# A change to a kernel

A Trainium2 kernel in raw Bass. Each change is traced through the code before it is run; then its result is given, and at the end why.

## The inputs

The reference program's inputs, by name, type and shape:

~~~text
r_item_emb_d128: float32 [2048, 128]
r_item_id: int32 [2048]
r_likes_level: int32 [2048]
r_views_level: int32 [2048]
r_item_seq: int32 [2048, 50]
L0_rec_item_table: float32 [91718, 128]
L0_rec_cate_table: float32 [11, 128]
L0_rec_mm_w: float32 [128, 128]
L0_rec_mm_b: float32 [128]
L0_rec_mm_ln_g: float32 [128]
L0_rec_mm_ln_b: float32 [128]
L0_rec_aw1: float32 [512, 64]
L0_rec_ab1: float32 [64]
L0_rec_aw2: float32 [64, 1]
L0_rec_ab2: float32 [1]
L0_rec_se_w1: float32 [5, 2]
L0_rec_se_b1: float32 [2]
L0_rec_se_w2: float32 [2, 5]
L0_rec_se_b2: float32 [5]
L0_rec_bil_W: float32 [4, 128, 128]
L0_rec_cross_K: float32 [2, 1920, 1920]
L0_rec_cross_bias: float32 [2, 1920]
L0_rec_w1: float32 [1920, 512]
L0_rec_b1: float32 [512]
L0_rec_ln1g: float32 [512]
L0_rec_ln1b: float32 [512]
L0_rec_w2: float32 [512, 256]
L0_rec_b2: float32 [256]
L0_rec_ln2g: float32 [256]
L0_rec_ln2b: float32 [256]
L0_rec_w3: float32 [256, 1]
L0_rec_b3: float32 [1]
~~~

## The kernel

This version passes the check below. Parts that the changes do not touch are left out, as marked.

~~~python
from contextlib import ExitStack
import concourse.bass as bass
from concourse import mybir
ALU = mybir.AluOpType
ACT = mybir.ActivationFunctionType
AX = mybir.AxisListType
F32 = mybir.dt.float32
F32R = mybir.dt.float32r
I32 = mybir.dt.int32
P = 128
EMB = 128
SEQ = 50
# ... lines 13 to 19 stand in the diff
NB = TPC * P
GRP = 10
SUB = 5
NG = SEQ // GRP
KG = 5
UNITS = FEATS // KG
H1 = 512
H2 = 256
RING = 3
WRING = 5
SBUFS = 3
BANKS = 3
# ... lines 32 to 34 left out
DMA = 16
ROWS = {}
_at = 0
for _name, _n in (("mm_b", EMB), ("mm_g", EMB), ("mm_lb", EMB), ("ab1", HID), ("aw2", HID), ("b1", H1),
                  ("b2", H2), ("se_w1", 2 * FIELDS), ("se_b1", 2), ("se_w2", 2 * FIELDS), ("se_b2", FIELDS),
# ... lines 40 to 46 left out
for _name, _n in (("g1", 4), ("lb1", 4), ("g2", 2), ("lb2", 2), ("w3", 2), ("cb", 2 * FEATS), ("ab1t", 1), ("aw2h", 2)):
# ... lines 48 to 50 left out
BLOCKS = 2 * FEATS * UNITS
STREAM = BLOCKS + FEATS
STEPS = 2 * FEATS
# ... lines 54 to 58 left out
class Step:
    def __init__(self, chunk, k):
        self.chunk, self.k = chunk, k
        self.layer, self.n = (None, None) if chunk is None else divmod(k, FEATS)
        self.grp = self.open = self.summed = None
        self.fetch = self.aim = self.swing = self.share = self.neg = None
        self.fold = self.gate = self.lift = self.pair = None
        self.fc = TILES[chunk - 1] if chunk else 0
def make_plan():
    lead = 3
    open_steps = lead + NG * TILES[0] + 5
# ... lines 70 to 73 left out
    for j in range(TILES[0]):
        where.append([lead + NG * j + g for g in range(NG)])
    for c in range(1, CHUNKS):
        at = open_steps + STEPS * (c - 1)
        where += [[at + k for k in ks] for ks in GROUP_STEPS[TILES[c]]]
    for t, ks in enumerate(where):
        for g, k in enumerate(ks):
            plan[k].grp = plan[k + 1].open = plan[k + 2].summed = (t, g)
        s, last = ks[0], ks[-1]
        plan[s - 3].aim = plan[s - 2].swing = plan[s - 1].share = plan[s].neg = t
        plan[max(s - 5, 0)].fetch = t
        plan[last + 2].fold = plan[last + 3].gate = plan[last + 4].lift = plan[last + 5].pair = t
        if t >= SBUFS:
            assert max(s - 5, 0) > where[t - SBUFS][-1] + 4
    return plan[:open_steps], [plan[open_steps + STEPS * c:open_steps + STEPS * (c + 1)] for c in range(CHUNKS)]
def load_order():
    order = [("w", 0), ("w", 1)]
    for c in range(CHUNKS):
        if c:
            order.append(("r", c, FEATS - 1))
        for b in range(STREAM):
            w = c * STREAM + b
            if w + 2 < CHUNKS * STREAM:
                order.append(("w", w + 2))
            k = b - BLOCKS
            if k > 0 and c + 1 < CHUNKS:
                order.append(("r", c + 1, k - 1))
    return order
def link(eng, sem, ins):
    ins.then_inc(sem, 1)
    eng.wait_ge(sem, 1).then_inc(sem, -1)
def build(nc, idx_d, table_d, cate_d, embT_d, rows_d, cols_d, mmw_d, aw1_d, bil_d, kx_d, w1_d, w2_d, out_d, ntiles):
    assert sum(TILES) == ntiles
# ... lines 107 to 112 stand in the diff
            return ctx.enter_context(nc.semaphore(name))
        dnn_d = nc.dram_tensor("dnn_scratch", (FEATS, P, ntiles, P), F32, kind="Internal").ap()
        img_d = nc.dram_tensor("img_scratch", (ntiles, P, EMB), F32, kind="Internal").ap()
        xps = ps("xps", [P, BANKS + 1, 512])
        FCB = BANKS
        mps = xps[:, FCB, :]
        aps = ps("aps", [P, 2 * 512])
        tps = aps[:, 0:SUB * P]
        gps = aps[:, SUB * P:(SUB + 1) * P]
# ... lines 122 to 135 stand in the diff
        eT = sb("eT", [P, 2, SUB * P])
        teT = sb("teT", [P, 2, SUB * P])
        hidT = sb("hidT", [P, SUB * P])
        idx_all = sb("idx_all", [P, ntiles, SEQ + 3], I32)
        S = sb("S", [P, SBUFS, FIELDS, EMB])
        tT = sb("tT", [P, 2, P])
# ... lines 142 to 151 left out
        cb = tiny[:, 0:2]
# ... lines 153 to 166 left out
        se10 = sb("se10", [P, 2 * FIELDS])
        dn = sb("dn", [P, TPC * H1 // P, P])
        h1 = dn[:].rearrange("p f b -> p (f b)").rearrange("p (t n) -> p t n", t=TPC)
        def h1_T(j):
            return h1[:, j, :].rearrange("p (k b) -> p k b", b=P)
        def h2(j):
            return h1[:, j, 0:H2]
        def pairs(T):
            return [range(2 * q, min(2 * q + 2, T)) for q in range((T + 1) // 2)]
        def g2T(js, k):
            return h1[:, js[0]:js[-1] + 1, H2 + k * P:H2 + (k + 1) * P]
# ... lines 178 to 185 left out
        bil = sb("bil", [P, 4, EMB])
        w2 = sb("w2", [P, H1 // P, H2])
        aw1 = xnew[:, 0:4 * HID].rearrange("p (q n) -> p q n", q=4)
# ... lines 189 to 196 left out
        def col(name, k, n=1):
            a, _ = COLS[name]
            return cols[:, a + k:a + k + n]
# ... lines 200 to 214 left out
        dve_done = sem("dve_done")
        raw_landed = [sem(f"raw_landed{i}") for i in range(WRING)]
        w_free = sem("w_free")
        r_free = sem("r_free")
        split_free = sem("split_free")
# ... lines 220 to 232 stand in the diff
        tp_ready = sem("tp_ready")
        tp_free = sem("tp_free")
        eT_ready = sem("eT_ready")
        eT_free = sem("eT_free")
        te_ready = sem("te_ready")
# ... lines 238 to 242 left out
        sum_done = sem("sum_done")
        scaled = sem("scaled")
# ... lines 245 to 259 left out
        dn_full = sem("dn_full")
# ... lines 261 to 273 left out
        order = load_order()
        raw_slot = {item: i % WRING for i, item in enumerate(order)}
        TOTAL = CHUNKS * STREAM
        def width(w):
            return KG * P if w % STREAM < BLOCKS else H1
        def split_slot(w):
# ... lines 280 to 285 stand in the diff
        @block.sync
        def _(sp):
            sp.dma_start(idx_all[:], idx_d).then_inc(idx_in, DMA)
            sp.dma_start(dn[:].rearrange("p f b -> p (f b)"), embT_d).then_inc(img_in, DMA)
            sp.dma_start(mmw, mmw_d).then_inc(img_in, DMA)
            sp.dma_start(img_rows.rearrange("p q n -> p (q n)"), rows_d[:, 0:IMG_ROWS]).then_inc(img_in, DMA)
            sp.dma_start(rows[:], rows_d[:, IMG_ROWS:NROWS]).then_inc(consts_in, DMA)
            sp.dma_start(cols[:], cols_d).then_inc(consts_in, DMA)
            sp.dma_start(aw1, aw1_d.rearrange("(q p) n -> p q n", p=P)).then_inc(consts_in, DMA)
            sp.dma_start(bil[:], bil_d.rearrange("i d e -> d i e")).then_inc(late_in, DMA)
# ... lines 296 to 304 stand in the diff
                    src = kx_d[b] if b < BLOCKS else w1_d[(b - BLOCKS) * P:(b - BLOCKS + 1) * P, :]
                    sp.dma_start(raw[:, slot, 0:width(item[1])], src).then_inc(raw_landed[slot], DMA)
                else:
                    c, k = item[1:]
                    if k == 0:
                        sp.wait_ge(dnn_stored, DMA * (BASE[c] + TILES[c] - TILES[0]))
                    src = dnn_d[k, :, BASE[c]:BASE[c] + TILES[c], :].rearrange("p t b -> p (t b)")
                    sp.dma_start(raw[:, slot, 0:span(c)], src).then_inc(raw_landed[slot], DMA)
            sp.wait_ge(res_ready, 1).then_inc(res_ready, -1)
            sp.dma_start(out_d, tgt[0:ntiles, :]).then_inc(out_stored, DMA)
            sp.wait_ge(out_stored, DMA)
        @block.gpsimd
        def _(pool):
# ... lines 318 to 321 left out
            pool.wait_ge(idx_in, DMA)
            def gather(dst, table, t, s, landed):
# ... lines 324 to 326 left out
                ).then_inc(landed, DMA)
# ... lines 328 to 343 left out
        def _(pe):
            mm = nc.tensor.matmul
            def images():
                pe.wait_ge(img_in, 3 * DMA)
                for t in range(ntiles):
                    last = mm(xps[:, t // 4, (t % 4) * P:(t % 4 + 1) * P], dn[:, t, :], mmw, start=True, stop=True)
                last.then_inc(img_mm, 1)
            def transposes(t, g, u, swing=False):
                if u == 0:
                    pe.wait_ge(e_landed[g], (t + 1) * (DMA * GRP))
                pe.wait_ge(tp_free, 1).then_inc(tp_free, -1)
                for s in range(SUB):
                    last = nc.tensor.transpose(tps[:, s * P:(s + 1) * P], e_sub(g, u, s), ident[:])
                if swing:
                    pe.wait_ge(tgt_ready, 1).then_inc(tgt_ready, -1)
                    last = nc.tensor.transpose(gps, tgt[:], ident[:])
                last.then_inc(tp_ready, 1)
# ... lines 361 to 364 left out
            def hidden():
                pe.wait_ge(te_ready, 2).then_inc(te_ready, -2)
                for a, b in ((0, 512), (512, SUB * P)):
                    if a:
                        pe.wait_ge(hscore_free, 1).then_inc(hscore_free, -1)
                    for u in range(2):
                        last = mm(hsum[u * HID:(u + 1) * HID, a:b], A12[:], eT[:, u, a:b], start=True, stop=False)
                    if b == SUB * P:
                        last.then_inc(eT_free, 2)
                    for u in range(2):
                        last = mm(hsum[u * HID:(u + 1) * HID, a:b], A3[:], teT[:, u, a:b], start=False, stop=True)
                last.then_inc(h_ready, 1)
            def score():
                pe.wait_ge(hid_ready, 1).then_inc(hid_ready, -1)
                for s in range(SUB):
                    last = mm(hscore[:, 2 * s:2 * s + 2], hidT[:, s * P:(s + 1) * P], col("aw2h", 0, 2), start=True, stop=True)
                last.then_inc(score_ready, 1)
            def head_share(t):
# ... lines 383 to 385 left out
                mm(mps[:, P:2 * P], A02[:], tT[:, par, :], start=True, stop=True)
                mm(mps[:, 2 * P:2 * P + 1], tT[:, par, :], avec[:], start=True, stop=True).then_inc(m_ready, 1)
            def tail_turn(t):
                pe.wait_ge(se_ready, 1).then_inc(se_ready, -1)
                pe.wait_ge(tp_free, 1).then_inc(tp_free, -1)
# ... lines 391 to 403 stand in the diff
                if kg == 0:
                    pe.wait_ge(bank_free, 1).then_inc(bank_free, -1)
                w = c * STREAM + (layer * FEATS + n) * UNITS + kg
                low = raw_slot["w", w]
                pe.wait_ge(w_ready, 1).then_inc(w_ready, -1)
                for i in range(KG):
                    k = kg * KG + i
                    if n == 0:
                        pe.wait_ge(x_ready, 1).then_inc(x_ready, -1)
                    wh, wl = Wh[:, kg, i * P:(i + 1) * P], Wl[:, low, i * P:(i + 1) * P]
                    m0 = mm(out, wh, Xh[:, k, 0:nb], start=(k == 0), stop=False)
                    m1 = mm(out, wh, Xl[:, k, 0:nb], start=False, stop=False)
# ... lines 416 to 428 stand in the diff
                for k in range(FEATS):
                    pe.wait_ge(w_ready, 1).then_inc(w_ready, -1)
                    pe.wait_ge(x_ready, 1).then_inc(x_ready, -1)
                    s, low = k % RING, raw_slot["w", c * STREAM + BLOCKS + k]
                    for b in tiles:
                        if k == 0 and b < BANKS:
                            pe.wait_ge(bank_free, 1).then_inc(bank_free, -1)
                        elif k == 0:
                            pe.wait_ge(bank4_free, 1).then_inc(bank4_free, -1)
                        out = xps[:, b, :]
                        xh, xl = X0h[:, k, b * P:(b + 1) * P], X0l[:, k, b * P:(b + 1) * P]
                        m0 = mm(out, xh, Wh[:, s, 0:H1], start=(k == 0), stop=False)
                        m1 = mm(out, xh, Wl[:, low, 0:H1], start=False, stop=False)
                        m2 = mm(out, xl, Wh[:, s, 0:H1], start=False, stop=(k == FEATS - 1))
                        if b == 0:
                            m0.then_inc(split_free, 1)
                            if c + 1 < CHUNKS and k:
                                m1.then_inc(x0_free, 1)
                            if k == FEATS - 1:
                                m2.then_inc(mm_done, 1)
                        if b == 1:
                            m0.then_inc(w_free, 1)
                m2.then_inc(mm_done, 1)
                for b in range(T, BANKS):
                    pe.wait_ge(bank_free, 1).then_inc(bank_free, -1)
            def fc_turn1(j, bank=FCB):
# ... lines 455 to 457 left out
                for k in range(H1 // P):
                    last = nc.tensor.transpose(xps[:, bank, k * P:(k + 1) * P], h1[:, j, k * P:(k + 1) * P], ident[:])
                last.then_inc(fT_ready, 1)
            def fc_w2(j, bank=FCB):
# ... lines 462 to 464 left out
                for k in range(H1 // P):
                    last = mm(xps[:, bank, 0:H2], h1_T(j)[:, k, :], w2[:, k, :], start=(k == 0), stop=(k == H1 // P - 1))
                last.then_inc(fmm_ready, 1)
            def fc_turn2(js, bank=FCB):
# ... lines 469 to 471 left out
                for k in range(H2 // P):
                    for i, j in enumerate(js):
                        at = (len(js) * k + i) * P
                        last = nc.tensor.transpose(xps[:, bank, at:at + P], h2(j)[:, k * P:(k + 1) * P], ident[:])
                last.then_inc(fT_ready, 1)
            def fc_w3(T):
                pe.wait_ge(g_ready, len(pairs(T))).then_inc(g_ready, -len(pairs(T)))
                pe.wait_ge(bank4_free, 1).then_inc(bank4_free, -1)
                for j in range(T):
                    for k in range(H2 // P):
                        last = mm(mps[:, j:j + 1], g2T([j], k)[:, 0, :], col("w3", k), start=(k == 0),
                                  stop=(k == H2 // P - 1))
                last.then_inc(fmm_ready, 1)
            def opening_step(p):
                if p.open:
                    hidden()
                if p.lift is not None:
                    tail_turn(p.lift)
                if p.grp:
                    transposes(*p.grp, 0)
                    transposes(*p.grp, 1, p.swing is not None)
                elif p.swing is not None:
                    head_turn()
                if p.open:
                    score()
# ... lines 497 to 503 stand in the diff
                if T and 2 <= k < T + 2:
                    fc_turn1(k - 2)
                if T and k == T + 3:
                    fc_turn2(pairs(T)[0])
                if T > 2 and k == T + 4:
# ... lines 509 to 513 left out
                if p.lift is not None:
                    tail_turn(p.lift)
                if p.grp:
                    transposes(*p.grp, 0)
                products(p.chunk, p.layer, p.n, 1)
                if p.grp:
                    transposes(*p.grp, 1, p.swing is not None)
                elif p.swing is not None:
                    head_turn()
                products(p.chunk, p.layer, p.n, 2)
                if T and 2 <= k < T + 2:
                    fc_w2(k - 2)
# ... lines 526 to 532 stand in the diff
            pe.wait_ge(ident_ok, 1)
            pe.wait_ge(consts_ok, 1)
            for p in opening:
                if p.lift == 0:
                    pe.wait_ge(late_in, 2 * DMA)
                opening_step(p)
# ... lines 539 to 542 left out
            T = TILES[-1]
# ... lines 544 to 553 left out
            nc.tensor.transpose(xps[0:ntiles, FCB, 0:P], probs[:, :], ident[:]).then_inc(probsT_ready, 1)
        @block.scalar
        def _(act):
            af = nc.scalar.activation
            def done(ins):
                link(act, act_done, ins)
            def images():
                act.wait_ge(img_var, 1).then_inc(img_var, -1)
                af(img_sd, img_mv[:, :, 1], ACT.Sqrt, bias=eps[:]).then_inc(img_sd_ready, 1)
                act.wait_ge(img_norm, 1).then_inc(img_norm, -1)
                flat = dn[:].rearrange("p t n -> p (t n)")
                af(flat, flat, ACT.Gelu).then_inc(img_gelu, 1)
                act.wait_ge(img_gelu, 1).then_inc(img_gelu, -1)
                act.dma_start(img_d.rearrange("t p n -> p t n"), dn[:]).then_inc(img_stored, DMA)
                act.wait_ge(img_stored, DMA)
            def head_fetch(t):
                b = t % SBUFS
                act.dma_start(S[:, b, 3, :], img_d[t]).then_inc(img_landed[b], DMA)
            def copy_eT(u, swing=None):
                act.wait_ge(tp_ready, 1).then_inc(tp_ready, -1)
                act.wait_ge(eT_free, 1).then_inc(eT_free, -1)
                if swing is not None:
                    done(af(tT[:, swing % 2, :], gps, ACT.Copy))
                    act.sem_inc(tT_ready, 1)
                done(af(eT[:, u, :], tps, ACT.Copy))
                act.sem_inc(tp_free, 1)
                act.sem_inc(eT_ready, 1)
            def copy_tT(t):
                act.wait_ge(tp_ready, 1).then_inc(tp_ready, -1)
                done(af(tT[:, t % 2, :], gps, ACT.Copy))
                act.sem_inc(tp_free, 1)
                act.sem_inc(tT_ready, 1)
            def exps(g):
                act.wait_ge(sc_ready, 1).then_inc(sc_ready, -1)
                if g:
                    af(corr[:, g:g + 1], nmax[:, g - 1:g], ACT.Exp, scale=-1.0, bias=nmax[:, g:g + 1])
                done(af(pw[:], sc[:, g, :], ACT.Exp, bias=nmax[:, g:g + 1], accum_out=gsum[:, g:g + 1]))
                act.sem_inc(p_ready, 1)
            def weigh(g):
                for s in range(GRP):
                    x = e[:, g * GRP + s, :]
                    last = af(x, x, ACT.Copy, scale=pw[:, s:s + 1])
                last.then_inc(weighed, 1)
            def tail_gate():
# ... lines 598 to 630 stand in the diff
            def fc_sd(T):
                act.wait_ge(fvar_ready, 1).then_inc(fvar_ready, -1)
                af(fsd[:, 0:T], fmv[:, 0:T, 1], ACT.Sqrt, bias=eps[:]).then_inc(fsd_ready, 1)
            def fc_gelu1(j, bank=FCB):
                act.wait_ge(fT_ready, 1).then_inc(fT_ready, -1)
                for k in range(H1 // P):
                    last = af(h1_T(j)[:, k, :], xps[:, bank, k * P:(k + 1) * P], ACT.Gelu, scale=col("g1", k), bias=col("lb1", k))
                done(last)
# ... lines 639 to 641 left out
            def fc_gelu2(js, bank=FCB):
                act.wait_ge(fT_ready, 1).then_inc(fT_ready, -1)
                n = len(js)
                for k in range(H2 // P):
                    last = af(g2T(js, k), xps[:, bank, n * k * P:n * (k + 1) * P].rearrange("p (t b) -> p t b", t=n),
                              ACT.Gelu, scale=col("g2", k), bias=col("lb2", k))
                done(last)
                if bank == FCB:
# ... lines 650 to 656 stand in the diff
                    head_fetch(p.fetch)
                if p.summed:
                    exps(p.summed[1])
                    weigh(p.summed[1])
                if p.gate is not None:
                    tail_gate()
                if p.lift is not None:
                    tail_copy(p.lift)
                if p.grp:
                    copy_eT(0)
# ... lines 667 to 674 stand in the diff
                    r_hi(c, FEATS - 1)
                unit(c, 3 * k)
                if p.fetch is not None:
                    head_fetch(p.fetch)
                if p.summed:
                    exps(p.summed[1])
                    weigh(p.summed[1])
                if p.n or p.layer:
                    x_hi(*((c, p.layer, p.n - 1) if p.n else (c, 0, FEATS - 1)))
                if p.gate is not None:
                    tail_gate()
                if p.lift is not None:
                    tail_copy(p.lift)
# ... lines 688 to 696 left out
                if p.pair is not None:
                    tail_store(p.pair)
                if p.grp:
                    copy_eT(1, p.swing)
                elif p.swing is not None:
# ... lines 702 to 705 left out
            def w1_stage(c):
                for k in range(FEATS):
                    unit(c, BLOCKS + k)
                    if k == 0:
                        x_hi(c, 1, FEATS - 1)
                    if c + 1 < CHUNKS and k:
                        r_hi(c + 1, k - 1)
            act.sem_inc(S_free, SBUFS)
            act.sem_inc(tp_free, 1)
            act.sem_inc(eT_free, 2)
            act.wait_ge(consts_ok, 1).then_inc(consts_ok, -1)
# ... lines 717 to 725 stand in the diff
                w1_stage(c)
            T = TILES[-1]
            fc_sd(T)
            for j in range(T):
                fc_gelu1(j, j)
# ... lines 731 to 734 left out
            af(probs[:], logits[:], ACT.Exp, scale=-1.0).then_inc(lexp_ready, 1)
        @block.vector
        def _(dve):
            v = nc.vector
            def done(ins):
                link(dve, dve_done, ins)
            def images():
                dve.wait_ge(img_mm, 1).then_inc(img_mm, -1)
                psum = xps[:].rearrange("p k n -> p (k n)").rearrange("p (t n) -> p t n", n=EMB)
                def wide(q):
                    return img_rows[:, q:q + 1, :].to_broadcast([P, ntiles, EMB])
                done(v.tensor_tensor(dn[:], psum, wide(0), ALU.add))
                for t in range(ntiles):
                    last = v.bn_stats(img_stats[:, t, :], dn[:, t, :])
                done(last)
                for t in range(ntiles):
                    last = v.bn_aggr(img_mv[:, t, :], img_stats[:, t, :])
                last.then_inc(img_var, 1)
                dve.wait_ge(img_sd_ready, 1).then_inc(img_sd_ready, -1)
                done(v.reciprocal(img_sd, img_sd))
                for t in range(ntiles):
                    last = v.tensor_scalar(dn[:, t, :], dn[:, t, :], img_mv[:, t, 0:1], img_sd[:, t:t + 1],
                                           ALU.subtract, ALU.mult)
                done(last)
                done(v.tensor_tensor(dn[:], dn[:], wide(1), ALU.mult))
                v.tensor_tensor(dn[:], dn[:], wide(2), ALU.add).then_inc(img_norm, 1)
            def head_aim(t):
                par, b = t % 2, t % SBUFS
                dve.wait_ge(img_landed[b], (t // SBUFS + 1) * DMA)
                dve.wait_ge(feat_landed[b], (t // SBUFS + 1) * (3 * DMA))
                done(v.tensor_tensor(tgt[:], S[:, b, 2, :], S[:, b, 3, :], ALU.add))
                dve.sem_inc(tgt_ready, 1)
                done(v.tensor_scalar(keep[:, par, :], idx_all[:, t, 0:SEQ], 0.0, None, ALU.not_equal))
                done(v.tensor_scalar(mbias[:, par, :], idx_all[:, t, 0:SEQ], 0.0, MASKED, ALU.is_equal, ALU.mult))
            def head_neg(t):
                par = t % 2
                dve.wait_ge(m_ready, 1).then_inc(m_ready, -1)
                done(v.tensor_scalar(negT[:, par, :], mps[:, P:2 * P], col("ab1t", 0), -1.0, ALU.add, ALU.mult))
                done(v.tensor_scalar(cb[:, par:par + 1], mps[:, 2 * P:2 * P + 1], aconst[:], None, ALU.add))
                dve.sem_inc(bank4_free, 1)
            def times_target(t, u):
                par = t % 2
                dve.wait_ge(eT_ready, 1).then_inc(eT_ready, -1)
                v.tensor_tensor(teT[:, u, :].rearrange("p (s b) -> p s b", s=SUB), eT[:, u, :].rearrange("p (s b) -> p s b", s=SUB),
                                tT[:, par:par + 1, :].to_broadcast([P, SUB, P]), ALU.mult).then_inc(te_ready, 1)
# ... lines 780 to 784 left out
            def softmax_max(t, g):
# ... lines 786 to 788 left out
                done(v.scalar_tensor_tensor(out=sc[:, g, :], in0=hscore, scalar=cb[:, par:par + 1], in1=keep[:, par, k],
                                            op0=ALU.add, op1=ALU.mult))
                dve.sem_inc(hscore_free, 1)
                done(v.tensor_tensor(sc[:, g, :], sc[:, g, :], mbias[:, par, k], ALU.add))
                done(v.tensor_reduce(gmax[:], sc[:, g, :], AX.X, ALU.max))
                before = nmax[:, g - 1:g] if g else -LEAST
                v.tensor_scalar(nmax[:, g:g + 1], gmax[:], -1.0, before, ALU.mult, ALU.min).then_inc(sc_ready, 1)
            def softmax_sum(g):
# ... lines 797 to 799 left out
                else:
                    done(v.scalar_tensor_tensor(out=rsum[:, g:g + 1], in0=rsum[:, g - 1:g], scalar=corr[:, g:g + 1],
                                                in1=gsum[:, g:g + 1], op0=ALU.mult, op1=ALU.add))
                if g == NG - 1:
                    done(v.reciprocal(rinv[:], rsum[:, g:g + 1]))
            def history_sum(g, out, a, b, n):
                at = g * GRP
                x = e[:, at + a:at + a + n, :]
                v.tensor_tensor(x if out is None else out, x if out is None else e[:, at + a, :],
                                e[:, at + b:at + b + n, :] if out is None else e[:, at + b, :], ALU.add).then_inc(hist_done, 1)
            def history_step():
                dve.wait_ge(hist_done, 1).then_inc(hist_done, -1)
            def history_end(par, g):
                history_step()
                if g:
                    done(v.scalar_tensor_tensor(out=acc[:, par, :], in0=acc[:, par, :], scalar=corr[:, g:g + 1],
                                                in1=e[:, g * GRP, :], op0=ALU.mult, op1=ALU.add))
# ... lines 817 to 829 left out
            def tail_fold(t):
                b = t % SBUFS
                done(v.tensor_scalar(S[:, b, 4, :], acc[:, t % 2, :], rinv[:], None, ALU.mult))
                done(v.tensor_reduce(z5[:], S[:, b, :, :], AX.X, ALU.add))
                w1v = row("se_w1").rearrange("p (j f) -> p j f", j=2)
                done(v.scalar_tensor_tensor(out=se10[:].rearrange("p (j f) -> p j f", j=2),
                                            in0=z5[:].rearrange("p (o f) -> p o f", o=1).to_broadcast([P, 2, FIELDS]),
                                            scalar=1.0 / EMB, in1=w1v, op0=ALU.mult, op1=ALU.mult))
                done(v.tensor_reduce(se2[:], se10[:].rearrange("p (j f) -> p j f", j=2), AX.X, ALU.add))
                done(v.tensor_tensor(se2[:], se2[:], row("se_b1"), ALU.add))
                done(v.tensor_scalar(se2[:], se2[:], 0.0, None, ALU.max))
                w2v = row("se_w2").rearrange("p (f j) -> p f j", j=2)
                done(v.tensor_tensor(se10[:].rearrange("p (f j) -> p f j", j=2),
                                     se2[:].rearrange("p (o j) -> p o j", o=1).to_broadcast([P, FIELDS, 2]), w2v, ALU.mult))
                done(v.tensor_reduce(g5[:], se10[:].rearrange("p (f j) -> p f j", j=2), AX.X, ALU.add))
                done(v.tensor_tensor(g5[:], g5[:], row("se_b2"), ALU.add))
                dve.sem_inc(gate_ready, 1)
            def tail_gate_apply(t):
                b = t % SBUFS
                dve.wait_ge(gexp_ready, 1).then_inc(gexp_ready, -1)
                done(v.tensor_scalar(g5[:], g5[:], 1.0, None, ALU.add))
                done(v.reciprocal(g5[:], g5[:]))
# ... lines 852 to 874 stand in the diff
                v.tensor_tensor(Wl[:, rs, 0:n], raw[:, rs, 0:n], Wh[:, slot, 0:n].bitcast(F32),
                                ALU.subtract).then_inc(lo_done, 1)
            def w_out():
                dve.wait_ge(lo_done, 1).then_inc(lo_done, -1)
                dve.sem_inc(w_ready, 1)
            def r_lo(c, k):
                rs = raw_slot["r", c, k]
                dve.wait_ge(hi_done, 1).then_inc(hi_done, -1)
                done(v.tensor_tensor(X0l[:, k, 0:span(c)], raw[:, rs, 0:span(c)], X0h[:, k, 0:span(c)].bitcast(F32), ALU.subtract))
# ... lines 884 to 916 stand in the diff
                done(v.bn_aggr(fmv[:, j, :], fstats[:]))
            def fc_rstd(T):
                dve.wait_ge(fsd_ready, 1).then_inc(fsd_ready, -1)
                done(v.reciprocal(frstd[:, 0:T], fsd[:, 0:T]))
            def fc_norm(j, x):
                return v.tensor_scalar(x, x, fmv[:, j, 0:1], frstd[:, j:j + 1], ALU.subtract, ALU.mult)
# ... lines 923 to 926 left out
            def fc_bias2(j, bank=FCB):
                dve.wait_ge(fmm_ready, 1).then_inc(fmm_ready, -1)
                done(v.tensor_tensor(h2(j), xps[:, bank, 0:H2], row("b2"), ALU.add))
# ... lines 930 to 937 left out
            def fc_logits(c):
                dve.wait_ge(fmm_ready, 1).then_inc(fmm_ready, -1)
                done(v.tensor_scalar(logits[:, BASE[c]:BASE[c] + TILES[c]], mps[:, 0:TILES[c]], row("b3"), None, ALU.add))
                dve.sem_inc(bank4_free, 1)
            def h1_bias(b):
                done(v.tensor_tensor(h1[:, b, :], xps[:, b, :], row("b1"), ALU.add))
                dve.sem_inc(bank_free if b < BANKS else bank4_free, 1)
            def h1_rest(c):
                dve.wait_ge(mm_done, 1).then_inc(mm_done, -1)
                for b in range(1, TILES[c]):
                    h1_bias(b)
                if TILES[c] < BANKS:
                    dve.sem_inc(bank_free, BANKS - TILES[c])
            def opening_step(p):
                if p.neg is not None:
                    head_neg(p.neg)
                if p.summed:
                    softmax_max(*p.summed)
                if p.open:
                    hidden_max(p.open[0])
# ... lines 958 to 964 stand in the diff
                if p.gate is not None:
                    tail_gate_apply(p.gate)
                if p.fold is not None:
# ... lines 968 to 975 stand in the diff
                if c and k == 0:
                    r_lo(c, FEATS - 1)
                if prev:
                    x_sum(c, prev[2])
                if p.summed:
# ... lines 981 to 989 left out
                if p.neg is not None:
# ... lines 991 to 999 left out
                    history(*p.summed)
                unit(c, 3 * k + 1)
                if prev:
                    x_lo(*prev)
                unit_out(c, 3 * k + 1)
# ... lines 1005 to 1011 stand in the diff
                unit(c, 3 * k + 2)
                unit_out(c, 3 * k + 2)
                if p.gate is not None:
                    tail_gate_apply(p.gate)
                if p.fold is not None:
                    tail_fold(p.fold)
                if p.aim is not None:
# ... lines 1019 to 1029 left out
            def w1_stage(c):
                for k in range(FEATS):
                    if k == 0:
                        x_sum(c, FEATS - 1)
                        x_scale(c, 1, FEATS - 1)
                        x_end(c, 1, FEATS - 1)
                    if k == FEATS - 1:
                        dve.wait_ge(mm_done, 1).then_inc(mm_done, -1)
                        h1_bias(0)
                    unit(c, BLOCKS + k)
                    unit_out(c, BLOCKS + k)
                    if k == 0:
                        x_lo(c, 1, FEATS - 1)
                    if c + 1 < CHUNKS and k:
                        r_lo(c + 1, k - 1)
            dve.sem_inc(bank_free, BANKS)
# ... lines 1046 to 1048 left out
            dve.wait_ge(consts_in, (NCONST - 1) * DMA)
            done(v.tensor_tensor(A02[:, 0:HID], aw1[:, 0, :], aw1[:, 2, :], ALU.add))
            done(v.tensor_copy(A02[:, HID:2 * HID], A02[:, 0:HID]))
            part = xnew[:, 4 * HID:5 * HID]
            done(v.tensor_tensor(part, A02[:, 0:HID], row("aw2"), ALU.mult))
            done(v.tensor_reduce(avec[:], part, AX.X, ALU.add))
            done(v.tensor_tensor(part, row("ab1"), row("aw2"), ALU.mult))
            done(v.tensor_reduce(aconst[:], part, AX.X, ALU.add))
            done(v.tensor_tensor(aconst[:], aconst[:], row("ab2"), ALU.add))
            done(v.tensor_copy(A3[:], aw1[:, 3, :]))
            done(v.tensor_tensor(A12[:], aw1[:, 1, :], aw1[:, 2, :], ALU.subtract))
            done(v.tensor_scalar(col("cb", 0, FEATS), col("cb", 0, FEATS), 1.0, None, ALU.add))
            dve.sem_inc(consts_ok, 2)
            dve.wait_ge(idx_in, DMA)
# ... lines 1063 to 1072 stand in the diff
                    step(p)
                w1_stage(c)
            c, T = CHUNKS - 1, TILES[-1]
            fc_stats(0, h1[:, 0, :])
            dve.wait_ge(mm_done, 1).then_inc(mm_done, -1)
            for j in range(1, T):
                h1_bias(j)
                fc_stats(j, h1[:, j, :])
            if T < BANKS:
                dve.sem_inc(bank_free, BANKS - T)
# ... lines 1083 to 1092 left out
            done(v.tensor_scalar(probs[:], probs[:], 1.0, None, ALU.add))
# ... lines 1094 to 1096 left out
            done(v.tensor_copy(tgt[0:ntiles, :], xps[0:ntiles, FCB, 0:P]))
            dve.sem_inc(res_ready, 1)
def kernel(**inputs):
# ... lines 1100 to 1103 left out
    batch = x["r_item_seq"].shape[0]
# ... lines 1105 to 1112 left out
    cols = {"g1": x["ln1g"], "lb1": x["ln1b"], "g2": x["ln2g"], "lb2": x["ln2b"], "w3": x["w3"], "cb": x["cross_bias"],
            "ab1t": np.tile(x["ab1"], 2), "aw2h": np.concatenate([x["aw2"].reshape(-1), blank, blank, x["aw2"].reshape(-1)])}
    host = {
# ... lines 1116 to 1124 left out
        "cross_K": x["cross_K"].reshape(2, UNITS, KG, P, FEATS, P).transpose(0, 4, 1, 3, 2, 5)
                   .reshape(2 * FEATS * UNITS, P, KG * P),
# ... lines 1127 to 1131 left out
    for name, a in host.items():
        a = np.ascontiguousarray(a)
        arrays[f"in_{name}"] = a
        args.append(nc.dram_tensor(f"in_{name}", a.shape, mybir.dt.from_np(a.dtype), kind="ExternalInput").ap())
# ... lines 1136 to 1139 left out
~~~

## The check

Each version is built for the chip and then run in the instruction-level simulator with its race detector on. The run must end, and the outputs must be finite and agree with the reference within bounds. A version can fail by a data race, a semaphore race, a deadlock, NaN or inf, wrong values, a read of memory that it has not written, or a refusal by the build. The simulator fills memory that was never written with NaN and refuses most reads of bytes that still belong to an earlier tile.

## Change 1, to the kernel above

~~~diff
--- before.py
+++ after.py
@@ -13,7 +13,7 @@
 HID = 64
 FIELDS = 5
 FEATS = FIELDS + FIELDS * (FIELDS - 1) // 2
-TILES = (4, 4, 4, 4)
+TILES = (1, 3, 4, 4, 4)
 CHUNKS = len(TILES)
 BASE = tuple(sum(TILES[:c]) for c in range(CHUNKS))
 TPC = max(TILES)
@@ -107,6 +107,11 @@
     with ExitStack() as ctx:
         def sb(name, shape, dt=F32):
             return ctx.enter_context(nc.sbuf_tensor(name, shape, dt))
+        def sb_twice(name, shape, first, second):
+            at = -(-nc.sbuf_base // 32) * 32
+            buffer = sb(name, shape, first)
+            assert nc.sbuf_base == at + 4 * shape[1] * shape[2]
+            return buffer, nc.alloc_sbuf_tensor_at(name + "_too", shape, second, offset=at)
         def ps(name, shape):
             return ctx.enter_context(nc.psum_tensor(name, shape, F32))
         def sem(name):
@@ -122,14 +127,11 @@
         hps = ps("hps", [P, 2 * 512])
         hsum = hps[:, 0:SUB * P]
         hscore = hps[:, SUB * P:SUB * P + GRP]
-        X0h = sb("X0h", [P, FEATS, NB], F32R)
+        X0h, X0 = sb_twice("X0h", [P, FEATS, NB], F32R, F32)
         X0l = sb("X0l", [P, FEATS, NB], F32R)
-        X1h = sb("X1h", [P, FEATS, NB], F32R)
+        X1h, X1 = sb_twice("X1h", [P, FEATS, NB], F32R, F32)
         X1l = sb("X1l", [P, FEATS, NB], F32R)
-        raw_at = -(-nc.sbuf_base // 32) * 32
-        raw = sb("raw", [P, WRING, KG * P])
-        assert nc.sbuf_base == raw_at + 4 * WRING * KG * P
-        Wl = nc.alloc_sbuf_tensor_at("Wl", [P, WRING, KG * P], F32R, offset=raw_at)
+        raw, Wl = sb_twice("raw", [P, WRING, KG * P], F32, F32R)
         Wh = sb("Wh", [P, RING, KG * P], F32R)
         xnew = sb("xnew", [P, NB])
         e = sb("e", [P, NG * GRP, EMB])
@@ -220,13 +222,13 @@
         hi_done = sem("hi_done")
         w_ready = sem("w_ready")
         x_ready = sem("x_ready")
+        plain_done = sem("plain_done")
         x0_free = sem("x0_free")
         bank_free = sem("bank_free")
         mm_done = sem("mm_done")
         xnew_ready = sem("xnew_ready")
         xhi_done = sem("xhi_done")
         dnn_stored = sem("dnn_stored")
-        dn_free = sem("dn_free")
         feat_landed = [sem(f"feat_landed{i}") for i in range(SBUFS)]
         e_landed = [sem(f"e_landed{i}") for i in range(NG)]
         S_free = sem("S_free")
@@ -280,6 +282,12 @@
             return w % RING
         def span(c):
             return TILES[c] * P
+        def plain_x(layer, k, a, b):
+            return (X1 if layer else X0)[:, k, a:b]
+        def tail_out(t, a, b):
+            if t < TILES[0]:
+                return X0[:, a:b, t * P:(t + 1) * P]
+            return dn[:, a:b, :]
         def e_sub(g, u, s):
             return e[:, g * GRP + 2 * s + u, :]
         block = ctx.enter_context(nc.Block())
@@ -296,9 +304,12 @@
             sp.dma_start(w2[:], w2_d.rearrange("(k p) n -> p k n", p=P)).then_inc(late_in, DMA)
             for i, item in enumerate(order):
                 slot = raw_slot[item]
-                if i >= WRING and order[i - WRING][0] == "w":
+                old = order[i - WRING] if i >= WRING else ("none",)
+                if old[0] == "w" and old[1] < STREAM - 1:
+                    sp.wait_ge(plain_done, old[1] + 1)
+                elif old[0] == "w":
                     sp.wait_ge(w_free, 1).then_inc(w_free, -1)
-                elif i >= WRING:
+                elif old[0] == "r":
                     sp.wait_ge(r_free, 1).then_inc(r_free, -1)
                 if item[0] == "w":
                     c, b = divmod(item[1], STREAM)
@@ -391,13 +402,47 @@
                 for f in range(FIELDS):
                     last = nc.tensor.transpose(tps[:, f * P:(f + 1) * P], S[:, t % SBUFS, f, :], ident[:])
                 last.then_inc(tp_ready, 1)
-            def tail_bilinear():
+            def tail_bilinear(t):
                 pe.wait_ge(seT_ready, 1).then_inc(seT_ready, -1)
                 pe.wait_ge(bank4_free, 1).then_inc(bank4_free, -1)
                 for i in range(4):
-                    last = mm(mps[:, i * P:(i + 1) * P], bil[:, i, :], dn[:, i, :], start=True, stop=True)
+                    last = mm(mps[:, i * P:(i + 1) * P], bil[:, i, :], tail_out(t, i, i + 1)[:, 0, :], start=True, stop=True)
                 last.then_inc(m_ready, 1)
+            def plain_products(layer, n, kg):
+                nb, w = span(0), (layer * FEATS + n) * UNITS + kg
+                out, slot = xps[:, n % BANKS, 0:nb], raw_slot["w", w]
+                if kg == 0:
+                    pe.wait_ge(bank_free, 1).then_inc(bank_free, -1)
+                pe.wait_ge(raw_landed[slot], DMA).then_inc(raw_landed[slot], -DMA)
+                for i in range(KG):
+                    k = kg * KG + i
+                    if n == 0:
+                        pe.wait_ge(x_ready, 1).then_inc(x_ready, -1)
+                    last = mm(out, raw[:, slot, i * P:(i + 1) * P], plain_x(layer, k, 0, nb), start=(k == 0), stop=(k == FEATS - 1))
+                    if i == 0 and w:
+                        last.then_inc(plain_done, 1)
+                if kg == UNITS - 1:
+                    last.then_inc(mm_done, 1)
+            def plain_w1():
+                T = TILES[0]
+                for k in range(FEATS):
+                    slot = raw_slot["w", BLOCKS + k]
+                    pe.wait_ge(raw_landed[slot], DMA).then_inc(raw_landed[slot], -DMA)
+                    pe.wait_ge(x_ready, 1).then_inc(x_ready, -1)
+                    for j in range(T):
+                        if k == 0:
+                            pe.wait_ge(bank_free, 1).then_inc(bank_free, -1)
+                        for a, b in ((0, H1),) if k < FEATS - 1 else ((0, H2), (H2, H1)):
+                            last = mm(xps[:, j, a:b], plain_x(0, k, j * P, (j + 1) * P), raw[:, slot, a:b],
+                                      start=(k == 0), stop=(k == FEATS - 1))
+                            if j == 0 and a == 0:
+                                last.then_inc(plain_done, 1)
+                last.then_inc(mm_done, 2)
+                for j in range(T, BANKS):
+                    pe.wait_ge(bank_free, 1).then_inc(bank_free, -1)
             def products(c, layer, n, kg):
+                if c == 0:
+                    return plain_products(layer, n, kg)
                 Xh, Xl = (X0h, X0l) if layer == 0 else (X1h, X1l)
                 nb = span(c)
                 out = xps[:, n % BANKS, 0:nb]
@@ -416,13 +461,14 @@
                     m2 = mm(out, wl, Xh[:, k, 0:nb], start=False, stop=(k == FEATS - 1))
                     if i == 0:
                         m0.then_inc(split_free, 1)
-                        if c and layer == 0 and n == 0 and kg == 0:
+                        if layer == 0 and n == 0 and kg == 0:
                             m1.then_inc(x0_free, 1)
-                        if w:
-                            m2.then_inc(w_free, 1)
+                        m2.then_inc(w_free, 1)
                 if kg == UNITS - 1:
                     m2.then_inc(mm_done, 1)
             def w1_products(c):
+                if c == 0:
+                    return plain_w1()
                 T = TILES[c]
                 assert T > 1
                 tiles = [b for b in (0, 1, 3, 2) if b < T]
@@ -497,7 +543,7 @@
                 if p.share is not None:
                     head_share(p.share)
                 if p.lift is not None:
-                    tail_bilinear()
+                    tail_bilinear(p.lift)
             def step(p):
                 T, k = p.fc, p.k
                 products(p.chunk, p.layer, p.n, 0)
@@ -526,7 +572,7 @@
                 if p.share is not None:
                     head_share(p.share)
                 if p.lift is not None:
-                    tail_bilinear()
+                    tail_bilinear(p.lift)
                 if p.open:
                     score()
             images()
@@ -598,33 +644,33 @@
                 act.wait_ge(gate_ready, 1).then_inc(gate_ready, -1)
                 af(g5[:], g5[:], ACT.Exp, scale=-1.0).then_inc(gexp_ready, 1)
             def tail_copy(t):
-                if 0 < t <= TILES[0]:
-                    act.wait_ge(dn_free, 1).then_inc(dn_free, -1)
-                elif t:
+                if t > TILES[0]:
                     act.wait_ge(dnn_stored, DMA * (t - TILES[0]))
                 act.wait_ge(tp_ready, 1).then_inc(tp_ready, -1)
-                done(af(dn[:, 0:FIELDS, :].rearrange("p s b -> p (s b)"), tps, ACT.Copy))
+                done(af(tail_out(t, 0, FIELDS), tps.rearrange("p (s b) -> p s b", b=P), ACT.Copy))
                 act.sem_inc(tp_free, 1)
                 act.sem_inc(S_free, 1)
                 act.sem_inc(seT_ready, 1)
             def tail_store(t):
                 act.wait_ge(dn_full, 1).then_inc(dn_full, -1)
                 act.dma_start(dnn_d[:, :, t, :].rearrange("f p b -> p f b"), dn[:, 0:FEATS, :]).then_inc(dnn_stored, DMA)
-            def tail_hi(j):
-                act.wait_ge(dn_full, 1).then_inc(dn_full, -1)
-                af(X0h[:, :, j * P:(j + 1) * P], dn[:, 0:FEATS, :], ACT.Copy).then_inc(hi_done, 1)
             def w_hi(w):
                 rs, n = raw_slot["w", w], width(w)
                 act.wait_ge(raw_landed[rs], DMA).then_inc(raw_landed[rs], -DMA)
-                if w > 1:
+                if w > STREAM + 1:
                     act.wait_ge(split_free, 1).then_inc(split_free, -1)
                 af(Wh[:, split_slot(w), 0:n], raw[:, rs, 0:n], ACT.Copy).then_inc(hi_done, 1)
             def r_hi(c, k):
                 rs = raw_slot["r", c, k]
                 act.wait_ge(raw_landed[rs], DMA).then_inc(raw_landed[rs], -DMA)
-                act.wait_ge(x0_free, 1).then_inc(x0_free, -1)
+                if c == 1 and k < FEATS - 1:
+                    act.wait_ge(plain_done, BLOCKS + k + 1)
+                else:
+                    act.wait_ge(x0_free, 1).then_inc(x0_free, -1)
                 af(X0h[:, k, 0:span(c)], raw[:, rs, 0:span(c)], ACT.Copy).then_inc(hi_done, 1)
             def x_hi(c, layer, n):
+                if c == 0:
+                    return
                 act.wait_ge(xnew_ready, 1).then_inc(xnew_ready, -1)
                 Xh = X1h if layer == 0 else X0h
                 af(Xh[:, n, 0:span(c)], xnew[:, 0:span(c)], ACT.Copy).then_inc(xhi_done, 1)
@@ -650,7 +696,7 @@
                     act.sem_inc(bank4_free, 1)
                 act.sem_inc(g_ready, 1)
             def unit(c, b):
-                if c * STREAM + b + 2 < TOTAL:
+                if STREAM <= c * STREAM + b + 2 < TOTAL:
                     w_hi(c * STREAM + b + 2)
             def opening_step(p):
                 if p.fetch is not None:
@@ -667,8 +713,6 @@
                     copy_eT(1, p.swing)
                 elif p.swing is not None:
                     copy_tT(p.swing)
-                if p.pair is not None:
-                    tail_hi(p.pair)
             def step(p):
                 c, k, T = p.chunk, p.k, p.fc
                 if c and k == 0:
@@ -717,9 +761,6 @@
             images()
             for p in opening:
                 opening_step(p)
-                if p.k == 6:
-                    w_hi(0)
-                    w_hi(1)
             for c in range(CHUNKS):
                 for p in chunks[c]:
                     step(p)
@@ -852,23 +893,19 @@
                 done(v.tensor_tensor(S[:, b, :, :], S[:, b, :, :],
                                      g5[:].rearrange("p (f o) -> p f o", o=1).to_broadcast([P, FIELDS, EMB]), ALU.mult))
                 dve.sem_inc(se_ready, 1)
-            def tail_pairs():
+            def tail_pairs(t):
                 dve.wait_ge(m_ready, 1).then_inc(m_ready, -1)
                 at = FIELDS
                 for i in range(4):
                     n = FIELDS - 1 - i
-                    v.tensor_tensor(dn[:, at:at + n, :], dn[:, i + 1:FIELDS, :],
+                    v.tensor_tensor(tail_out(t, at, at + n), tail_out(t, i + 1, FIELDS),
                                     mps[:, i * P:(i + 1) * P].rearrange("p (o b) -> p o b", o=1).to_broadcast([P, n, P]),
                                     ALU.mult).then_inc(dve_done, 1)
                     at += n
                 dve.wait_ge(dve_done, 4).then_inc(dve_done, -4)
                 dve.sem_inc(bank4_free, 1)
-                dve.sem_inc(dn_full, 1)
-            def tail_lo(j):
-                dve.wait_ge(hi_done, 1).then_inc(hi_done, -1)
-                hi = X0h[:, :, j * P:(j + 1) * P].bitcast(F32)
-                done(v.tensor_tensor(X0l[:, :, j * P:(j + 1) * P], dn[:, 0:FEATS, :], hi, ALU.subtract))
-                dve.sem_inc(dn_free, 1)
+                if t >= TILES[0]:
+                    dve.sem_inc(dn_full, 1)
             def w_lo(w):
                 rs, slot, n = raw_slot["w", w], split_slot(w), width(w)
                 dve.wait_ge(hi_done, 1).then_inc(hi_done, -1)
@@ -884,33 +921,46 @@
                 dve.sem_inc(x_ready, 1)
                 dve.sem_inc(r_free, 1)
             def x_sum(c, n):
+                if c == 0:
+                    return
                 nb = span(c)
                 v.tensor_tensor(xnew[:, 0:nb], X0h[:, n, 0:nb].bitcast(F32), X0l[:, n, 0:nb].bitcast(F32), ALU.add).then_inc(sum_done, 1)
             def x_scale(c, layer, n):
                 nb = span(c)
-                dve.wait_ge(sum_done, 1).then_inc(sum_done, -1)
+                if c == 0:
+                    out, x0 = xnew[:, 0:nb] if layer else plain_x(1, n, 0, nb), plain_x(0, n, 0, nb)
+                else:
+                    out, x0 = xnew[:, 0:nb], xnew[:, 0:nb]
+                    dve.wait_ge(sum_done, 1).then_inc(sum_done, -1)
                 dve.wait_ge(mm_done, 1).then_inc(mm_done, -1)
-                v.scalar_tensor_tensor(out=xnew[:, 0:nb], in0=xps[:, n % BANKS, 0:nb], scalar=col("cb", layer * FEATS + n),
-                                       in1=xnew[:, 0:nb], op0=ALU.add, op1=ALU.mult).then_inc(scaled, 1)
+                v.scalar_tensor_tensor(out=out, in0=xps[:, n % BANKS, 0:nb], scalar=col("cb", layer * FEATS + n),
+                                       in1=x0, op0=ALU.add, op1=ALU.mult).then_inc(scaled, 1)
             def x_end(c, layer, n):
                 nb = span(c)
                 dve.wait_ge(scaled, 1).then_inc(scaled, -1)
                 dve.sem_inc(bank_free, 1)
+                if c == 0:
+                    if layer == 1:
+                        done(v.tensor_tensor(plain_x(0, n, 0, nb), xnew[:, 0:nb], plain_x(1, n, 0, nb), ALU.add))
+                    dve.sem_inc(x_ready, 1)
+                    return
                 if layer == 1:
                     done(v.tensor_tensor(xnew[:, 0:nb], xnew[:, 0:nb], X1h[:, n, 0:nb].bitcast(F32), ALU.add))
                     done(v.tensor_tensor(xnew[:, 0:nb], xnew[:, 0:nb], X1l[:, n, 0:nb].bitcast(F32), ALU.add))
                 dve.sem_inc(xnew_ready, 1)
             def x_lo(c, layer, n):
+                if c == 0:
+                    return
                 nb = span(c)
                 Xh, Xl = (X1h, X1l) if layer == 0 else (X0h, X0l)
                 dve.wait_ge(xhi_done, 1).then_inc(xhi_done, -1)
                 done(v.tensor_tensor(Xl[:, n, 0:nb], xnew[:, 0:nb], Xh[:, n, 0:nb].bitcast(F32), ALU.subtract))
                 dve.sem_inc(x_ready, 1)
             def unit(c, b):
-                if c * STREAM + b + 2 < TOTAL:
+                if STREAM <= c * STREAM + b + 2 < TOTAL:
                     w_lo(c * STREAM + b + 2)
             def unit_out(c, b):
-                if c * STREAM + b + 2 < TOTAL:
+                if STREAM <= c * STREAM + b + 2 < TOTAL:
                     w_out()
             def fc_stats(j, x):
                 done(v.bn_stats(fstats[:], x))
@@ -958,7 +1008,7 @@
                 if p.summed:
                     history(*p.summed)
                 if p.pair is not None:
-                    tail_pairs()
+                    tail_pairs(p.pair)
                 if p.grp:
                     times_target(p.grp[0], 0)
                     times_target(p.grp[0], 1)
@@ -968,8 +1018,6 @@
                     tail_fold(p.fold)
                 if p.aim is not None:
                     head_aim(p.aim)
-                if p.pair is not None:
-                    tail_lo(p.pair)
             def step(p):
                 c, k, T = p.chunk, p.k, p.fc
                 prev = (c, p.layer, p.n - 1) if p.n else (c, 0, FEATS - 1) if p.layer else None
@@ -1005,7 +1053,7 @@
                 if T and k == T + 5:
                     fc_logits(c - 1)
                 if p.pair is not None:
-                    tail_pairs()
+                    tail_pairs(p.pair)
                 if p.grp:
                     times_target(p.grp[0], 0)
                     times_target(p.grp[0], 1)
@@ -1063,10 +1111,6 @@
             images()
             for p in opening:
                 opening_step(p)
-                if p.k == 6:
-                    for w in range(2):
-                        w_lo(w)
-                        w_out()
             dve.sem_inc(x_ready, FEATS)
             for c in range(CHUNKS):
                 for p in chunks[c]:
~~~

### Trace

**Step 1. Inventory of hunks.**
- `TILES` (4,4,4,4) → (1,3,4,4,4): `CHUNKS`=5, `BASE`=(0,1,4,8,12), sum 16.
- `sb_twice`: F32 and F32R names for X0h/X0, X1h/X1, raw/Wl.
- Semaphores: `plain_done` added, `dn_free` removed.
- `plain_x`, `tail_out` helpers added.
- SP: slot release by `plain_done`, `w_free` or `r_free`.
- PE: `tail_bilinear(t)`, `plain_products`, `plain_w1`, conditions on `x0_free` and `w_free`.
- ACT: `tail_copy` target, `tail_hi` gone, `w_hi` threshold, `r_hi` wait, early return in `x_hi`, `unit` bound, opening `w_hi` calls gone.
- DVE: `tail_pairs(t)`, `tail_lo` gone, `x_sum`/`x_scale`/`x_end`/`x_lo` branches, `unit` bounds, opening splits gone.

**Step 2. Plan.** `open_steps` = 3+5·1+5 = 13. Tile 0 has groups at steps 3..7, fold 9, gate 10, lift 11, pair 12, all within 0..12. Tiles 1..3 run in chunk 0's steps through `GROUP_STEPS[3]`. That table's lines are left out, so its entry for 3 cannot be examined. The assert for t=3 needs s−5 > 11.

**Step 3. Aliases.** X0h takes 4·15·512 = 30720 bytes, a multiple of 32, and the assert has the form that raw had. No space is added. Does any F32R matmul read bytes last written under the F32 name? `products` for c≥1 reads X0h after `r_hi` and `r_lo`, and X1h after `x_hi`, each over `span(c)`. The F32R writer comes first in each case.

**Step 4. Tail of tile 0.** ACT writes `X0[:, 0:5, 0:128]` from `tps` viewed [P,5,128], then raises `seT_ready`. PE reads X0 and raises `m_ready`. DVE's four writes cover features 5–8, 9–11, 12–13 and 14, closed by `dve.wait_ge(dve_done, 4)`. `dve.sem_inc(x_ready, FEATS)` follows the opening, so all 15 features exist before PE's first product. `dn_full` is not raised for t=0 and ACT no longer waits on it there.

**Step 5. dn without `dn_free`.** Tile 1 is the first to write dn. Its earlier use is the image store, closed by `act.wait_ge(img_stored, DMA)` on the same engine. Tile 2 waits for 16·1, tile 3 for 16·2, tile 4 for 16·3 on `dnn_stored`, so only one store is in flight. For r(1,0), SP waits 16·(1+3−1)=48, which is three stores. Could `h1_bias(0)` overwrite dn during a store? The load of w94 is issued after that SP wait, and W1's `mm_done` needs w94, so the stores have landed.

**Step 6. `plain_done` count.** w=0 does not raise it; w=n brings it to n at its first matmul. In `plain_w1`, k gives 90+k: the split at k=14 raises it only for a==0, so the maximum is 104. The Trainium skill's TensorE page states that matmuls start and complete in program order. Therefore value w+1 means every read of block w has ended. SP's largest wait is 103+1=104, and ACT's largest for `r_hi(1,13)` is 90+14=104. Both are reachable. The semaphore has one incrementing engine and is never lowered, so its two waiting engines cannot steal tokens.

**Step 7. Ring by index.** w0..w93 are items 0..93; r(1,0) is 94, w94 is 95, and they alternate to w104 at 115, w105 at 117, w106 at 119, r(1,13) at 120, r(1,14) at 121, w107 at 122.
- Item 5 replaces w0: `plain_done` ≥ 1, which needs w1, already loaded.
- Item 98, r(1,2), replaces w93: value 94 needs w94, item 95, already issued.
- Item 99, w96, replaces r(1,0): `r_lo(1,0)` needs `plain_done` 91, available from w91.
- Item 118 replaces w103: value 104 needs w104, item 115.
- Item 120 replaces w104: needs `w_free` from w105.

Is item 120 a cycle? DVE at W1 k=14 waits `mm_done`, runs `h1_bias(0)` and raises `bank_free` before `r_lo(1,13)`. PE then opens chunk 1's block 105, whose w item is 117 and whose split was made at k=13. Its first m2 raises `w_free`, and SP continues. No cycle exists.

**Step 8. `raw_landed`.** PE lowers it by 16 before the matmuls of w<105; ACT lowers it for r items and later w items. Each next DMA on a slot follows `plain_done`, `w_free` or `r_free`, all later than the lowering. One DMA per slot is in flight.

**Step 9. Split ring.** `unit` first acts at w=105, in W1 k=13 on both ACT and DVE, before r(1,12). The `hi_done` order matches. w=105 and 106 skip `split_free`; w=107 takes block 105's token. w=108 takes block 106's token, which proves block 105 finished with slot 0. Since 105 and 90 are multiples of 3, `Wh[:, kg]` and `k % RING` name the same slots. `w_free` starts with block 105 freeing w104 and block 106 freeing w105. `w1_products` raises it at b==1, and T is 3 or 4 there.

**Step 10. `x0_free`.** For r(1,0..13) `plain_done` 91+k shows W1 block k has finished reading X0[:,k]. r(1,14) takes the token of block 105's m1, after all of `plain_w1`. Chunk 1's W1 gives 14 tokens for chunk 2, and block 210 the fifteenth. DVE's own accesses to X0[:,k] precede the `x_ready` that PE consumed.

**Step 11. Cross arithmetic.** Layer 0 writes X1[n] = (psum + cb)·X0[n], where cb already holds +1. Layer 1 writes xnew = (psum + cb)·X0[n], then X0[n] = xnew + X1[n]. Does PE still need the old X0? All layer-0 products precede the layer-1 `mm_done` that `x_scale` waits on. The `scaled` wait and `done` order xnew reuse. `x_ready` totals 15+15+15 on both sides, and `x_end(0,1,14)` precedes `r_lo(1,0)` on DVE. At layer 1, n=0, k=14, PE needs `x_end(0,0,14)`, which waits only for the preceding product's `mm_done`.

**Step 12. PSUM and legality.** Plain products are fp32 by fp32 into one bank, N=128; W1 has N=512, then two halves at k=14 without `start`, so the bits remain set. `bank_free`: PE takes 1+2 at W1, where bank 0's earlier user is n=12; DVE returns 1 from `h1_bias(0)` and 2 from `h1_rest`. `mm_done` gets 2 at the end, taken by those two waits. No matmul carries two increments. DVE's fused operation has one PSUM input and one SBUF input.

**Step 13. T=1 and T=3 in FC.** `pairs(1)` has one range, `pairs(3)` two, matching `fc_turn2` and the `T > 2` branch. T=3 ends W1 at b=2 with its own `mm_done`. Some FC dispatch lines are left out.

**Step 14. Weighing.** No printed line gives a fault. The riskiest new access is ACT's overwrite of X0h[:,k] while W1 of chunk 0 may read it, closed by `act.wait_ge(plain_done, BLOCKS + k + 1)`. What stays open is the unseen schedule for 3 tiles and the FC dispatch for 1. A pass is the forecast.

Verdict before the run: it passes the check (chance of passing: 84 in 100).

### Result

The version failed with a semaphore race.

~~~text
SemaphoreRace: Activation (I-14889) waits for semaphore $122 raw_landed4 >= 16 but is not ordered after PE (I-5158) (decremented it to 0), which can make it false again after SP (I-238) (incremented it to 16) met it: on hardware the wait may pass before that, after it, or never.
~~~

## Why change 1 failed

Another version passed the same check. Against the failing version:

~~~diff
--- before.py
+++ after.py
@@ -223,6 +223,7 @@
         w_ready = sem("w_ready")
         x_ready = sem("x_ready")
         plain_done = sem("plain_done")
+        plain_landed = [sem(f"plain_landed{i}") for i in range(WRING)]
         x0_free = sem("x0_free")
         bank_free = sem("bank_free")
         mm_done = sem("mm_done")
@@ -314,7 +315,8 @@
                 if item[0] == "w":
                     c, b = divmod(item[1], STREAM)
                     src = kx_d[b] if b < BLOCKS else w1_d[(b - BLOCKS) * P:(b - BLOCKS + 1) * P, :]
-                    sp.dma_start(raw[:, slot, 0:width(item[1])], src).then_inc(raw_landed[slot], DMA)
+                    landed = raw_landed if c else plain_landed
+                    sp.dma_start(raw[:, slot, 0:width(item[1])], src).then_inc(landed[slot], DMA)
                 else:
                     c, k = item[1:]
                     if k == 0:
@@ -413,7 +415,7 @@
                 out, slot = xps[:, n % BANKS, 0:nb], raw_slot["w", w]
                 if kg == 0:
                     pe.wait_ge(bank_free, 1).then_inc(bank_free, -1)
-                pe.wait_ge(raw_landed[slot], DMA).then_inc(raw_landed[slot], -DMA)
+                pe.wait_ge(plain_landed[slot], DMA).then_inc(plain_landed[slot], -DMA)
                 for i in range(KG):
                     k = kg * KG + i
                     if n == 0:
@@ -427,14 +429,14 @@
                 T = TILES[0]
                 for k in range(FEATS):
                     slot = raw_slot["w", BLOCKS + k]
-                    pe.wait_ge(raw_landed[slot], DMA).then_inc(raw_landed[slot], -DMA)
+                    pe.wait_ge(plain_landed[slot], DMA).then_inc(plain_landed[slot], -DMA)
                     pe.wait_ge(x_ready, 1).then_inc(x_ready, -1)
                     for j in range(T):
                         if k == 0:
                             pe.wait_ge(bank_free, 1).then_inc(bank_free, -1)
                         for a, b in ((0, H1),) if k < FEATS - 1 else ((0, H2), (H2, H1)):
                             last = mm(xps[:, j, a:b], plain_x(0, k, j * P, (j + 1) * P), raw[:, slot, a:b],
-                                      start=(k == 0), stop=(k == FEATS - 1))
+                                      start=(k == 0), stop=(k == FEATS - 1 and b == H1))
                             if j == 0 and a == 0:
                                 last.then_inc(plain_done, 1)
                 last.then_inc(mm_done, 2)
~~~

Change 1 puts two consumers on one semaphore. In chunk 0 PE executes `pe.wait_ge(raw_landed[slot], DMA).then_inc(raw_landed[slot], -DMA)`, while ACT's `r_hi` waits on `raw_landed[rs]` and lowers it for r items.

Item 89 is w89 and item 94 is r(1,0); both use slot 4. ACT's wait for r(1,0) should be met by item 94. It stands before `act.wait_ge(plain_done, BLOCKS + k + 1)`, and in chunk 0 `unit` and `x_hi` no longer tie ACT to the weight stream. ACT can therefore see the 16 meant for PE, which PE then lowers to 0. The message gives this shape on `raw_landed4`; w89 against r(1,0) is the likely pair, since it names no blocks.

The rule, from the message: a wait must not be left unordered with a decrement that can make it false again. Before the change, ACT alone waited on and lowered `raw_landed`.

`plain_landed`, its choice in the SP load and the two PE waits give each semaphore one consumer, a cure. The changed `stop` is no part of the cure of this semaphore race.

A chip is exposed too (not run): engines synchronise only through semaphores. If ACT takes PE's 16, PE starves and ACT stays at `plain_done` ≥ 91.

The trace in hindsight. Step 8 stopped too soon at "One DMA per slot is in flight." That is true and orders increments after earlier lowerings, but it does not stop ACT from meeting an increment meant for PE. The step even listed PE and ACT as both lowering `raw_landed`. Step 6 raised token stealing for `plain_done`, which is never lowered, and the question was not carried to `raw_landed`, which is.

The printed order in `r_hi` shows it: the `raw_landed` wait comes first and the `plain_done` wait second, so the latter cannot protect the former. Step 7's indices gave the slots: 94 − 5 = 89, hence w89. The same gap recurs at item 98, r(1,2), against item 93, w93. ACT then holds only `plain_done` ≥ 92 from `r_hi(1,1)`, while w93's lowering is shown only by 93.

Step 14's riskiest access was indeed closed by its quoted line; the `raw_landed` wait that stands before it in `r_hi` was not weighed. Step 14's "No printed line gives a fault" was false: the two PE waits and the wait in `r_hi` are all printed.

To carry over. When a change moves some waits on a decremented semaphore to a second engine, check for each wait on either engine that it is ordered after the other engine's previous decrement, by something that stands before the wait itself.
